# Earlier issue of the first score unit through the denominator bank, finer query waits on the tensor engine, and a reordered prologue and tail

A Trainium2 kernel in raw Bass, reviewed for correctness before it was run.

## The reference

~~~python
import numpy as np
import jax
import jax.numpy as jnp
def _softmax(x, axis=-1):
    return jax.nn.softmax(x, axis=axis)
def _gelu(x):
    return jax.nn.gelu(x, approximate=True)
def _silu(x):
    return jax.nn.silu(x)
def _sigmoid(x):
    return jax.nn.sigmoid(x)
def _layernorm(x, axis=-1, eps=1e-05):
    m = jnp.mean(x, axis=axis, keepdims=True)
    v = jnp.var(x, axis=axis, keepdims=True)
    return (x - m) / jnp.sqrt(v + eps)
def _scatter_add(tgt, idx, src, axis=0):
    return tgt.at[idx].add(src)
def _segment_sum(src, seg, n):
    return jax.ops.segment_sum(src, seg, n)
kernel_name = 'mk_flamingo_gated_d1_seqx_r2_40905b'
def setup_inputs(seed: int=0):
    np.random.seed(seed)
    _w = jnp.asarray
    def _rec_inputs():
        import jax
        import jax.numpy as jnp
        _rk = jax.random.key(seed)
        x = -0.0002928 + 1 * jax.random.normal(jax.random.fold_in(_rk, 1), (4, 2048, 512), jnp.float32)
        _lenS = 2048 - jax.random.randint(jax.random.fold_in(_rk, 7), (4,), 0, max(1, 2048 // 4) + 1, jnp.int32)
        _lenS2 = 154 - jax.random.randint(jax.random.fold_in(_rk, 8), (4,), 0, max(1, 154 // 4) + 1, jnp.int32)
        _ctx_1024P = jax.random.normal(jax.random.fold_in(_rk, 11), (4, 16, 512), jnp.float32)
        _ctx_1024c = jax.random.dirichlet(jax.random.fold_in(_rk, 511), 0.3 * jnp.ones((16,), jnp.float32), (4, 154))
        _ctx_1024t = jnp.einsum('bsk,bkd->bsd', _ctx_1024c, _ctx_1024P)
        _ctx_1024t = _ctx_1024t * jax.lax.rsqrt(jnp.mean(jnp.square(_ctx_1024t)) + 1e-12) * 0.953939
        ctx_1024 = 4.13588e-05 + 0.999923 * (_ctx_1024t + 0.3 * jax.random.normal(jax.random.fold_in(_rk, 611), (4, 154, 512), jnp.float32))
        _g = jax.random.normal(jax.random.fold_in(_rk, 9001), (2, 1), jnp.float32)
        _g = jnp.sign(_g) * jnp.maximum(jnp.abs(_g), 1.0) + (_g == 0) * 1.0
        g_xattn = _g[0]
        g_ffn = _g[1]
        return (x, ctx_1024, g_xattn, g_ffn)
    x, ctx_1024, g_xattn, g_ffn = _rec_inputs()
    def _L0_xattn_setup():
        import jax, jax.numpy as jnp
        import numpy as np
        D_MODEL = 512
        N_HEADS = 16
        D_HEAD = D_MODEL // N_HEADS
        key = jax.random.key(seed)
        ks = jax.random.split(key, 6)
        query = jax.random.normal(ks[0], (2, 1024, D_MODEL), dtype=jnp.float32)
        context = jax.random.normal(ks[1], (2, 2048, D_MODEL), dtype=jnp.float32)
        s = 1.0 / np.sqrt(D_MODEL)
        Wq = jax.random.normal(ks[2], (D_MODEL, D_MODEL), dtype=jnp.float32) * s
        Wk = jax.random.normal(ks[3], (D_MODEL, D_MODEL), dtype=jnp.float32) * s
        Wv = jax.random.normal(ks[4], (D_MODEL, D_MODEL), dtype=jnp.float32) * s
        Wo = jax.random.normal(ks[5], (D_MODEL, D_MODEL), dtype=jnp.float32) * s
        return {'query': query, 'context': context, 'Wq': Wq, 'Wk': Wk, 'Wv': Wv, 'Wo': Wo}
    _L0_xattn_all = _L0_xattn_setup()
    _L0_xattn_in = {k: v for k, v in _L0_xattn_all.items() if k in ('Wq', 'Wk', 'Wv', 'Wo')}
    del _L0_xattn_all
    def _L0_ffn_setup():
        import jax, jax.numpy as jnp
        import numpy as np
        DIM = 512
        def _reference_tuple_inner(x, W_r, W_k, W_v, mu_r, mu_k):
            B, T, C = x.shape
            x_prev = jnp.concatenate([jnp.zeros((B, 1, C), x.dtype), x[:, :-1, :]], axis=1)
            xr = mu_r * x + (1.0 - mu_r) * x_prev
            xk = mu_k * x + (1.0 - mu_k) * x_prev
            r = jax.nn.sigmoid(jnp.einsum('btc,dc->btd', xr, W_r))
            k = jnp.einsum('btc,dc->btd', xk, W_k)
            k_act = jnp.square(jax.nn.relu(k))
            out = r * jnp.einsum('btc,dc->btd', k_act, W_v)
            new_state = x[:, -1, :]
            return (out, new_state)
        key = jax.random.key(seed)
        ks = jax.random.split(key, 6)
        B, T, C = (8, 1024, DIM)
        x = jax.random.normal(ks[0], (B, T, C), dtype=jnp.float32)
        s = 1.0 / np.sqrt(C)
        W_r = jax.random.uniform(ks[1], (C, C), jnp.float32, -s, s)
        W_k = jax.random.uniform(ks[2], (C, C), jnp.float32, -s, s)
        W_v = jax.random.uniform(ks[3], (C, C), jnp.float32, -s, s)
        mu_r = jax.random.uniform(ks[4], (C,), jnp.float32)
        mu_k = jax.random.uniform(ks[5], (C,), jnp.float32)
        return {'x': x, 'W_r': W_r, 'W_k': W_k, 'W_v': W_v, 'mu_r': mu_r, 'mu_k': mu_k}
    _L0_ffn_all = _L0_ffn_setup()
    _L0_ffn_in = {k: v for k, v in _L0_ffn_all.items() if k in ('W_r', 'W_k', 'W_v', 'mu_r', 'mu_k')}
    del _L0_ffn_all
    return {'x': x, 'ctx_1024': ctx_1024, 'g_xattn': g_xattn, 'g_ffn': g_ffn, 'L0_xattn_Wq': _L0_xattn_in['Wq'], 'L0_xattn_Wk': _L0_xattn_in['Wk'], 'L0_xattn_Wv': _L0_xattn_in['Wv'], 'L0_xattn_Wo': _L0_xattn_in['Wo'], 'L0_ffn_W_r': _L0_ffn_in['W_r'], 'L0_ffn_W_k': _L0_ffn_in['W_k'], 'L0_ffn_W_v': _L0_ffn_in['W_v'], 'L0_ffn_mu_r': _L0_ffn_in['mu_r'], 'L0_ffn_mu_k': _L0_ffn_in['mu_k']}
def reference(x, ctx_1024, g_xattn, g_ffn, L0_xattn_Wq, L0_xattn_Wk, L0_xattn_Wv, L0_xattn_Wo, L0_ffn_W_r, L0_ffn_W_k, L0_ffn_W_v, L0_ffn_mu_r, L0_ffn_mu_k):
    import jax
    import jax.numpy as jnp
    def _L0_xattn_ref(query, context, Wq, Wk, Wv, Wo):
        import jax, jax.numpy as jnp
        import numpy as np
        D_MODEL = 512
        N_HEADS = 16
        D_HEAD = D_MODEL // N_HEADS
        B, T_q, D = query.shape
        T_c = context.shape[1]
        Q = (query @ Wq.T).reshape(B, T_q, N_HEADS, D_HEAD)
        K = (context @ Wk.T).reshape(B, T_c, N_HEADS, D_HEAD)
        V = (context @ Wv.T).reshape(B, T_c, N_HEADS, D_HEAD)
        scale = jnp.sqrt(jnp.asarray(D_HEAD, dtype=query.dtype))
        scores = jnp.einsum('bqhd,bkhd->bhqk', Q, K) / scale
        attn = jax.nn.softmax(scores, axis=-1)
        out = jnp.einsum('bhqk,bkhd->bqhd', attn, V).reshape(B, T_q, D)
        return out @ Wo.T
    def _L0_ffn_ref(x, W_r, W_k, W_v, mu_r, mu_k):
        import jax, jax.numpy as jnp
        import numpy as np
        DIM = 512
        def _reference_tuple_inner(x, W_r, W_k, W_v, mu_r, mu_k):
            B, T, C = x.shape
            x_prev = jnp.concatenate([jnp.zeros((B, 1, C), x.dtype), x[:, :-1, :]], axis=1)
            xr = mu_r * x + (1.0 - mu_r) * x_prev
            xk = mu_k * x + (1.0 - mu_k) * x_prev
            r = jax.nn.sigmoid(jnp.einsum('btc,dc->btd', xr, W_r))
            k = jnp.einsum('btc,dc->btd', xk, W_k)
            k_act = jnp.square(jax.nn.relu(k))
            out = r * jnp.einsum('btc,dc->btd', k_act, W_v)
            new_state = x[:, -1, :]
            return (out, new_state)
        return _reference_tuple_inner(x, W_r, W_k, W_v, mu_r, mu_k)[0]
    x = x + jnp.tanh(g_xattn[0]) * _L0_xattn_ref(_layernorm(x, axis=-1), ctx_1024, L0_xattn_Wq, L0_xattn_Wk, L0_xattn_Wv, L0_xattn_Wo)
    x = x + jnp.tanh(g_ffn[0]) * _L0_ffn_ref(_layernorm(x, axis=-1), L0_ffn_W_r, L0_ffn_W_k, L0_ffn_W_v, L0_ffn_mu_r, L0_ffn_mu_k)
    return x
_drawn_inputs = setup_inputs
def setup_inputs(seed=0):
    import zlib
    import numpy as np
    out = dict(_drawn_inputs(seed))
    spreads = {}
    factors = {'L0_ffn_W_r': 3.328, 'L0_ffn_mu_r': 7.489}
    for name, (base, spread) in spreads.items():
        noise = np.random.default_rng([zlib.crc32(name.encode()), seed]).standard_normal(out[name].shape)
        drawn = base * np.exp(spread * noise) if base else spread * noise
        out[name] = jnp.asarray(drawn.astype(out[name].dtype))
    for name, factor in factors.items():
        out[name] = (out[name] * factor).astype(out[name].dtype)
    return out
~~~

## The kernel before

This version passed the check below.

Parts that the change does not touch are left out, as marked.

~~~python
from contextlib import ExitStack
import concourse.bass as bass
from concourse import mybir
F32 = mybir.dt.float32
F32R = mybir.dt.float32r
F16 = mybir.dt.float16
ALU = mybir.AluOpType
ACT = mybir.ActivationFunctionType
AX = mybir.AxisListType
HI, LO = 0, 1
PRODUCTS = ((HI, HI), (HI, LO), (LO, HI))
def flamingo_block(nc, x, ctx_tokens, g_xattn, g_ffn, Wq, Wk, Wv, Wo, W_r, W_k, W_v, mu_r, mu_k, out):
    B, T, D = x.shape
    S = ctx_tokens.shape[1]
    H = 16
    DH = D // H
    P = 128
    C = D // P
    G = H // 4
    N = 512
    TT = N // P
    BLOCKS = B * T // N
    PER_BATCH = T // N
    TAIL = 32
    OVER = P + TAIL - S
    SCALE = float(DH) ** -0.5
    EPS = 1e-5
# ... lines 28 to 30 left out
    k_scratch = nc.dram_tensor("k_scratch", [B, P, 2, G, P], F32, kind="Internal").ap()
    kt_scratch = nc.dram_tensor("kt_scratch", [P, 2, G, B * TAIL], F32, kind="Internal").ap()
    v_scratch = nc.dram_tensor("v_scratch", [B, P, 2, D], F16, kind="Internal").ap()
    vt_scratch = nc.dram_tensor("vt_scratch", [B, TAIL, 2, D], F16, kind="Internal").ap()
    with ExitStack() as ctx:
        def sb(name, shape, dt):
            return ctx.enter_context(nc.sbuf_tensor(name, shape, dt))
        def psum(name):
            return ctx.enter_context(nc.psum_tensor(name, [P, 512], F32))
        def sem(name):
            return ctx.enter_context(nc.semaphore(name))
# ... lines 42 to 81 left out
        diff = (th[:, :], xa[:, 1, :], xa[:, 2, :], tmp[:, 1, :])
        xk32 = (ring[:, C * X2W:C * X2W + N], ring[:, C * X2W + N:C * X2W + 2 * N], xa[:, 0, :], tmp[:, 0, :])
        s_bank = [psum(f"s_bank{n}") for n in range(3)]
        o_bank, d_bank = psum("o_bank"), psum("d_bank")
        g_bank = [psum(f"g_bank{n}") for n in range(3)]
        ident_ready, heads_ready, tails_ready, mask_ready, consts_ready = (
# ... lines 88 to 113 left out
        xT_done, xT_hi, xT_lo = sem("xT_done"), sem("xT_hi"), sem("xT_lo")
        q_done, q_hi, q_copied, q_lo = sem("q_done"), sem("q_hi"), sem("q_copied"), sem("q_lo")
        max_done = sem("max_done")
        reduced = sem("reduced")
        mm_ready, mT_done, mT_ready = sem("mm_ready"), sem("mT_done"), sem("mT_ready")
        scores_done = sem("scores_done")
        p_hi, p_full, p_lo = sem("p_hi"), sem("p_full"), sem("p_lo")
        av_done = sem("av_done")
        recip_ready, attn32_ready = sem("recip_ready"), sem("attn32_ready")
        attn_hi, attn_lo = sem("attn_hi"), sem("attn_lo")
        wo_done, x1_ready = sem("wo_done"), sem("x1_ready")
        x2_done, x2_ready = sem("x2_done"), sem("x2_ready")
        x2_first, carry_ready = sem("x2_first"), sem("carry_ready")
        diff_ready = sem("diff_ready")
        xk_mixed, xk_hi = sem("xk_mixed"), sem("xk_hi")
        xr_mixed, xr_hi = sem("xr_mixed"), sem("xr_hi")
        xk_lo, xr_lo = ([sem(n + "_lo12"), sem(n + "_lo03")] for n in ("xk", "xr"))
        k_done, relu_ready, k2_ready, k2_hi, k2_lo = (sem(n) for n in ("k_done", "relu_ready", "k2_ready", "k2_hi", "k2_lo"))
        r_done, th_ready, v_done, u_ready, out_ready = (sem(n) for n in ("r_done", "th_ready", "v_done", "u_ready", "out_ready"))
        WO_BANK, Q_BANK = (0, 1, 2, 1), (2, 0, 1, 2)
        K_BANK, R_BANK, V_BANK = (0, 1, 2, 0), (1, 0, 2, 1), (2, 1, 0, 2)
        SCORE_UNITS, MAX_UNITS = G * 5, TT * G + TT
        score_bank = [s_bank[(m + 1) % 3] for m in range(SCORE_UNITS)]
        max_bank = [s_bank[(SCORE_UNITS + n) % 3] for n in range(MAX_UNITS)]
        xT_bank = s_bank + [g_bank[0]]
        x2_bank = [(o_bank, d_bank)[t % 2] for t in range(TT)]
        mT_bank = o_bank
        KV_LOADS = 13
        early = ((Wk, buf1), (Wv, buf2), (Wq, WqT))
        late = ((Wo, WoT), (W_k, WkT2), (W_r, WrT), (W_v, WvT2))
        weights = early + late
        EARLY_UNITS, ALL_UNITS = C * len(early), C * len(weights)
        ring_nat = ring[:, 0:C * D].rearrange("p (c n) -> p c n", c=C)
        def late_units(n):
            return range(EARLY_UNITS + 3 * n, min(EARLY_UNITS + 3 * n + 3, ALL_UNITS))
        def nat_place(u):
            return u % 8 if u < EARLY_UNITS else u % 4
        def nat(u):
            place = nat_place(u)
            return x1[:, place, :] if place < 4 else ring_nat[:, place - 4, :]
        def nat_loads(u):
            return sum(nat_place(v) == nat_place(u) for v in range(u + 1))
        ctx_nat = ring[:, C * D:C * D + 2 * D].rearrange("p (m n) -> p m n", m=2)
        ctx_bank = (o_bank, d_bank)
        TILES, COLUMN = (1, 2, 2), (0, 2 * P, 0)
        FIRST_TILE, FIRST_UNIT = (0, 1, 3), (0, G + 1, 2 * G + 3)
        KV_UNITS = 3 * G + 5
# ... lines 161 to 166 left out
        def wait_lo(eng, pair, i, c):
            later(eng, pair[c in (0, 3)], 2 * i + 1 + c // 2)
        def later(eng, semaphore, value):
            if not isinstance(value, int) or value > 0:
                eng.wait_ge(semaphore, value)
        @block.sync
        def _(sp):
# ... lines 174 to 220 left out
            for n, m in enumerate((mu_r, mu_k)):
                sp.dma_start(mu[:, n, :], m.rearrange("(c p) -> p c", p=P), allow_slow_non_contiguous=True).then_inc(small_loaded, 16)
            for t in range(3):
                load_xa(0, t)
# ... lines 225 to 239 left out
            def step(i, ffn, pre):
                if pre:
                    sp.wait_ge(xT_done, (i + 1) * TT)
                    wait_lo(sp, xk_lo, i - 1, 2)
                    load_xa(i + 1, 0)
                    wait_lo(sp, xr_lo, i - 1, 2)
# ... lines 246 to 266 left out
            for t in range(TT):
                sp.wait_ge(out_stored[t], 16 * BLOCKS)
        @block.gpsimd
        def _(pool):
# ... lines 271 to 313 left out
            def difference(i, c):
                if c == 0:
                    pool.wait_ge(x2_ready, i * TT + TT)
                    pool.wait_ge(x2_first, i + 1)
                    later(pool, out_ready, i * TT)
                if c == 3:
                    pool.wait_ge(p_lo, (i + 1) * SCORE_UNITS)
                nc.gpsimd.tensor_tensor(diff[c], x2[:, c, 1:N + 1], x2[:, c, 0:N], ALU.subtract).then_inc(diff_ready, 1)
            def mix_low(i, dst, c, src, hi_ready, lo_ready):
                pool.wait_ge(hi_ready, i * C + c + 1)
                nc.gpsimd.tensor_tensor(dst[:, LO, c, :], src[c], dst[:, HI, c, :].bitcast(F32), ALU.subtract).then_inc(lo_ready[0], 1)
            def q_low(i, g):
                pool.wait_ge(q_copied, i * G + g + 1)
                nc.gpsimd.tensor_tensor(buf4[:, LO, g, :], tmp[:, 0, :], buf4[:, HI, g, :].bitcast(F32), ALU.subtract).then_inc(q_lo, 1)
            def k2_low(i, c):
                pool.wait_ge(k2_hi, i * C + c + 1)
                nc.gpsimd.tensor_tensor(buf1[:, LO, c, :], k2[c % 2], buf1[:, HI, c, :].bitcast(F32), ALU.subtract).then_inc(k2_lo, 1)
            def attn_low(i, g):
                pool.wait_ge(attn_hi, i * G + g + 1)
                nc.gpsimd.tensor_tensor(buf3[:, LO, g, :], tmp[:, 0, :], buf3[:, HI, g, :].bitcast(F32), ALU.subtract).then_inc(attn_lo, 1)
            for t in range(TT):
                norm(0, 0, t)
            for g in range(G):
                q_low(0, g)
            def step(i, ffn, pre):
# ... lines 339 to 359 left out
                for c in (1, 2):
                    mix_low(i, buf3, c, xk32, xk_hi, xk_lo)
            step(0, False, True)
            with pool.Fori(1, BLOCKS - 1) as i:
                step(i, True, True)
            step(BLOCKS - 1, True, False)
            for c in (1, 2):
                mix_low(BLOCKS - 1, buf2, c, diff, xr_hi, xr_lo)
            for c in range(C):
                k2_low(BLOCKS - 1, c)
        @block.scalar
        def _(act):
# ... lines 372 to 376 left out
            def ctx_high(item):
                for m in range(TILES[item]):
                    col = COLUMN[item] + P * m
                    act.wait_ge(ctx_transposed, FIRST_TILE[item] + m + 1)
                    if item == 2:
                        act.wait_ge(kv_done, G + 1)
                    high(buf3[:, HI, :, col:col + P], ctx_bank[m][:, :].rearrange("p (c n) -> p c n", c=C), ctx_hi)
            def keys_high(item):
                width = P * TILES[item]
                for g in range(G):
                    u = FIRST_UNIT[item] + g
                    act.wait_ge(kv_done, u + 1)
                    if item == 2:
                        act.wait_ge(kv_stored[0], 32)
                    high(buf4[:, HI, g, COLUMN[item]:COLUMN[item] + width], s_bank[u % 3][:, 0:width], kv_hi)
            def values_high(item):
                for m in range(TILES[item]):
                    u = FIRST_UNIT[item] + G + m
                    act.wait_ge(kv_done, u + 1)
                    if item == 0:
                        act.wait_ge(mask_ready, 1)
                        nc.scalar.activation(v_place(0, 0)[:, HI, :], s_bank[u % 3][:, :], ACT.Copy, scale=mask[:, :]).then_inc(kv_hi, 1)
                    else:
                        if item == 2:
                            act.wait_ge(kv_stored[1], 64)
                        high(v_place(item, m)[:, HI, :], s_bank[u % 3][:, :], kv_hi)
            for u in range(2 * C):
                weight_high(u)
            ctx_high(0)
            keys_high(0)
            ctx_high(1)
            values_high(0)
            for u in range(2 * C, EARLY_UNITS):
                weight_high(u)
            def norm1(i, t, first=False):
                act.wait_ge(norm_ready[0], i * TT + t + 1)
                nc.scalar.activation(x_tile(t, first), x_tile(t, first), ACT.Identity, bias=nb[:, 0, t:t + 1],
                                     scale=rstd[:, 0, t:t + 1]).then_inc(xn1_ready, 1)
            for t in range(TT):
                norm1(0, t, True)
            act.wait_ge(small_loaded, 64)
            nc.scalar.activation(gate_tanh[:, 0:2], gate[:, 0:2], ACT.Tanh).then_inc(gates_ready, 1)
            keys_high(1)
            ctx_high(2)
            values_high(1)
            keys_high(2)
            values_high(2)
            def norm2(i, t, pre):
                if t >= 2:
                    act.wait_ge(x2_done, i * TT + t - 1)
                elif pre:
                    act.wait_ge(xT_done, (i + 1) * TT + t + 2)
                act.wait_ge(norm_ready[1], i * TT + t + 1)
                nc.scalar.activation(xa[:, 1 + t % 2, :], x1[:, t, :], ACT.Identity, bias=nb[:, 1, t:t + 1],
                                     scale=rstd[:, 1, t:t + 1]).then_inc(xn2_ready, 1)
            def xT_high(i, t):
                act.wait_ge(xT_done, i * TT + t + 1)
                later(act, v_done, (i - 1) * TT)
                high(buf1[:, HI, :, P * t:P * t + P], xT_bank[t][:, :].rearrange("p (c n) -> p c n", c=C), xT_hi)
            def q_high(i, g):
                act.wait_ge(q_done, i * G + g + 1)
                high(buf4[:, HI, g, :], g_bank[Q_BANK[g]][:, :], q_hi)
                if g:
                    act.wait_ge(q_lo, i * G + g)
                else:
                    later(act, attn_lo, i * G)
                high(tmp[:, 0, :], g_bank[Q_BANK[g]][:, :], q_copied)
            def k_relu(i, c):
# ... lines 445 to 449 left out
                else:
                    wait_lo(act, xk_lo, i, 3)
                nc.scalar.activation(k2[c % 2], g_bank[K_BANK[c]][:, :], ACT.Relu).then_inc(relu_ready, 1)
            def k_square(i, c):
# ... lines 454 to 462 left out
            def exps(i, g, n):
                u = i * 5 * G + 5 * g + n
                bank = score_bank[5 * g + n]
                act.wait_ge(scores_done, u + 1)
                if n == 0:
                    if g == 0:
                        wait_lo(act, xk_lo, i - 1, 0)
                        wait_lo(act, xk_lo, i - 1, 1)
                        later(act, xr_mixed, i * C)
                    later(act, av_done, i * G + g)
                nc.scalar.activation(pq[:, n, HI, :], bank[:, :], ACT.Exp, scale=SCALE).then_inc(p_hi, 1)
                m = 5 * g + n
# ... lines 475 to 489 left out
            def x2_copy(i, t):
# ... lines 491 to 493 left out
                nc.scalar.activation(x2[:, :, 1 + P * t:1 + P * t + P],
                                     x2_bank[t][:, :].rearrange("p (c n) -> p c n", c=C), ACT.Copy).then_inc(x2_ready, 1)
            def mix_high(i, dst, c, src, mixed_ready, hi_ready):
                act.wait_ge(mixed_ready, i * C + c + 1)
# ... lines 498 to 509 left out
            def step(i, ffn, pre):
# ... lines 511 to 576 left out
                for c in range(C):
                    mix_high(i, buf3, c, xk32, xk_mixed, xk_hi)
            step(0, False, True)
            with act.Fori(1, BLOCKS - 1) as i:
                step(i, True, True)
            step(BLOCKS - 1, True, False)
            for c in range(C):
                mix_high(BLOCKS - 1, buf2, c, diff, xr_mixed, xr_hi)
            for c in range(C):
                relu_squared(BLOCKS - 1, c)
            for t in range(TT):
                tanh_r(BLOCKS - 1, t)
        @block.vector
        def _(dve):
# ... lines 591 to 594 left out
            def weight_low(units):
                for u in units:
                    dve.wait_ge(w_hi, u + 1)
                    wT, cols = weights[u // C][1], slice(P * (u % C), P * (u % C) + P)
                    low(wT[:, LO, :, cols], g_bank[u % 3][:, :].rearrange("p (c n) -> p c n", c=C), wT[:, HI, :, cols], w_lo)
            def ctx_low(item):
                for m in range(TILES[item]):
                    cols = slice(COLUMN[item] + P * m, COLUMN[item] + P * m + P)
                    dve.wait_ge(ctx_hi, FIRST_TILE[item] + m + 1)
                    low(buf3[:, LO, :, cols], ctx_bank[m][:, :].rearrange("p (c n) -> p c n", c=C), buf3[:, HI, :, cols], ctx_lo)
            def keys_low(item):
                cols = slice(COLUMN[item], COLUMN[item] + P * TILES[item])
                for g in range(G):
                    u = FIRST_UNIT[item] + g
                    dve.wait_ge(kv_hi, u + 1)
                    low(buf4[:, LO, g, cols], s_bank[u % 3][:, 0:P * TILES[item]], buf4[:, HI, g, cols], kv_lo)
            def values_low(item):
                for m in range(TILES[item]):
                    u, v = FIRST_UNIT[item] + G + m, v_place(item, m)
                    dve.wait_ge(kv_hi, u + 1)
                    if item == 0:
                        nc.vector.scalar_tensor_tensor(v[:, LO, :], s_bank[u % 3][:, :], mask[:, :], v[:, HI, :],
                                                       ALU.mult, ALU.subtract).then_inc(kv_lo, 1)
                    else:
                        nc.vector.tensor_tensor(v[:, LO, :], s_bank[u % 3][:, :], v[:, HI, :], ALU.subtract).then_inc(kv_lo, 1)
            def moments(which, i, t, src):
                n = i * TT + t + 1
                nc.vector.bn_stats(stats[:, which, t, :], src).then_inc(bn_ready[which], 1)
                dve.wait_ge(bn_ready[which], n)
                nc.vector.tensor_tensor(nm[:, which, t:t + 1], stats[:, which, t, 1:2], stats[:, which, t, 4:5], ALU.add).then_inc(sum_ready[which], 1)
                nc.vector.bn_aggr(mv[:, which, t, :], stats[:, which, t, :]).then_inc(aggr_ready[which], 1)
                dve.wait_ge(aggr_ready[which], n)
                dve.wait_ge(sum_ready[which], n)
                nc.vector.tensor_scalar(nm[:, which, t:t + 1], nm[:, which, t:t + 1], -0.5, None, ALU.mult).then_inc(mean_ready[which], 1)
            def moments1(i, t, first=False):
                dve.wait_ge(xa_loaded[t], 16 * (i + 1))
                moments(0, i, t, x_tile(t, first))
            weight_low(range(2 * C))
            dve.wait_ge(tails_ready, 1)
            nc.vector.reduce_max(mask[:, :], mx[:, 0, 0:B], AX.X).then_inc(mask_ready, 1)
            ctx_low(0)
            keys_low(0)
            ctx_low(1)
            values_low(0)
            weight_low(range(2 * C, EARLY_UNITS))
            for t in range(TT):
                moments1(0, t, True)
            keys_low(1)
            ctx_low(2)
            values_low(1)
            keys_low(2)
            values_low(2)
            dve.wait_ge(gates_ready, 1)
            nc.vector.tensor_scalar(gate[:, 2:3], gate_tanh[:, 0:1], 1.0, None, ALU.mult).then_inc(dve_small, 1)
            nc.vector.tensor_scalar(gate[:, 3:4], gate_tanh[:, 1:2], 0.5, None, ALU.mult).then_inc(dve_small, 1)
            dve.wait_ge(dve_small, 3)
            dve.wait_ge(consts_ready, 1)
            dve.wait_ge(small_loaded, 64)
            def xT_low(i, t):
                dve.wait_ge(xT_hi, i * TT + t + 1)
                cols = slice(P * t, P * t + P)
                src = xT_bank[t][:, :].rearrange("p (c n) -> p c n", c=C)
                nc.vector.tensor_tensor(buf1[:, LO, :, cols], src, buf1[:, HI, :, cols].bitcast(F32), ALU.subtract).then_inc(xT_lo, 1)
            def reduce_max(i, n):
                if n == 0:
                    later(dve, mT_done, i)
                dve.wait_ge(max_done, i * MAX_UNITS + n + 1)
                g, t = n // (TT + 1), n % (TT + 1)
                if t < TT:
                    nc.vector.reduce_max(mm[:, t, 4 * g:4 * g + 4], max_bank[n][:, :].rearrange("p (h s) -> p h s", h=4), AX.X).then_inc(reduced, 1)
                else:
                    nc.vector.reduce_max(mx[:, :, 4 * g:4 * g + 4], max_bank[n][:, :].rearrange("p (t h s) -> p t h s", t=TT, h=4), AX.X).then_inc(reduced, 1)
            def whole_max(i):
                dve.wait_ge(reduced, (i + 1) * MAX_UNITS)
                nc.vector.tensor_tensor(mm[:, :, 0:H], mm[:, :, 0:H], mx[:, :, :], ALU.max).then_inc(mm_ready, 1)
            def p_low(i, g, n):
                dve.wait_ge(p_full, i * 5 * G + 5 * g + n + 1)
                nc.vector.tensor_tensor(pq[:, n, LO, :], p32[(5 * g + n) % 2], pq[:, n, HI, :], ALU.subtract).then_inc(p_lo, 1)
            def attend(i, g):
                dve.wait_ge(av_done, i * G + g + 1)
                if g:
                    dve.wait_ge(attn_lo, i * G + g)
                nc.vector.reciprocal(tmp[:, 0, :], d_bank[:, :]).then_inc(recip_ready, 1)
                dve.wait_ge(recip_ready, i * G + g + 1)
                nc.vector.tensor_tensor(tmp[:, 0, :], o_bank[:, :], tmp[:, 0, :], ALU.mult).then_inc(attn32_ready, 1)
# ... lines 680 to 691 left out
            def first_column(i):
                dve.wait_ge(av_done, (i + 1) * G)
                dve.wait_ge(p_lo, (i + 1) * 5 * G)
                later(dve, carry_ready, i)
                nc.vector.tensor_scalar(x2[:, :, 0], carry[:, :], flag[:, bass.ds(i, 1)], None, ALU.mult).then_inc(x2_first, 1)
            def keep_carry(i):
                dve.wait_ge(x2_ready, (i + 1) * TT)
                dve.wait_ge(x2_first, i + 1)
                nc.vector.tensor_copy(carry[:, :], x2[:, :, N]).then_inc(carry_ready, 1)
            def mix_k(i, c, pre):
                dve.wait_ge(diff_ready, i * C + c + 1)
                if c == 2 and pre:
                    dve.wait_ge(xT_done, (i + 2) * TT)
                if c == 3:
                    dve.wait_ge(*((q_lo, (i + 2) * G) if pre else (attn_lo, (i + 1) * G)))
                nc.vector.scalar_tensor_tensor(xk32[c], diff[c], mu[:, 1, c:c + 1], x2[:, c, 0:N], ALU.mult, ALU.add).then_inc(xk_mixed, 1)
            def mix_r(i, c):
                dve.wait_ge(xk_mixed, i * C + c + 1)
                nc.vector.scalar_tensor_tensor(diff[c], diff[c], mu[:, 0, c:c + 1], x2[:, c, 0:N], ALU.mult, ALU.add).then_inc(xr_mixed, 1)
            def mix_low(i, dst, c, src, hi_ready, lo_ready):
                dve.wait_ge(hi_ready, i * C + c + 1)
                low(dst[:, LO, c, :], src[c], dst[:, HI, c, :], lo_ready[1])
            def xk(i, pre):
                for c in range(3):
                    mix_k(i, c, pre)
                mix_low(i, buf3, 0, xk32, xk_hi, xk_lo)
                mix_k(i, 3, pre)
                mix_low(i, buf3, 3, xk32, xk_hi, xk_lo)
            def xr(i):
                for c in range(C):
                    mix_r(i, c)
                for c in (0, 3):
                    mix_low(i, buf2, c, diff, xr_hi, xr_lo)
            for t in range(TT):
                xT_low(0, t)
            for n in range(MAX_UNITS):
                reduce_max(0, n)
            whole_max(0)
            def step(i, ffn, pre):
                if ffn:
                    xr(i - 1)
                else:
                    weight_low(late_units(0))
                for n in range(5):
                    p_low(i, 0, n)
                if not ffn:
                    weight_low(late_units(1))
                if ffn:
# ... lines 740 to 767 left out
                if pre:
                    for n in range(MAX_UNITS):
                        reduce_max(i + 1, n)
                    whole_max(i + 1)
                keep_carry(i)
                xk(i, pre)
            step(0, False, True)
            with dve.Fori(1, BLOCKS - 1) as i:
                step(i, True, True)
            step(BLOCKS - 1, True, False)
            xr(BLOCKS - 1)
            for t in range(TT):
                output(BLOCKS - 1, t)
        @block.tensor
        def _(pe):
# ... lines 783 to 804 left out
            def ctx_transposes(item):
                pe.wait_ge(ctx_loaded, 16 * (B, B + 2, B + 4)[item])
                later(pe, ctx_lo, FIRST_TILE[item])
                for m in range(TILES[item]):
                    transposed(ctx_bank[m], [ctx_nat[:, m, cols(c)] for c in range(C)]).then_inc(ctx_transposed, 1)
            def keys(item):
                first, width = COLUMN[item], P * TILES[item]
                pe.wait_ge(ctx_lo, FIRST_TILE[item] + TILES[item])
                for g in range(G):
                    u = FIRST_UNIT[item] + g
                    later(pe, kv_lo, u - 2)
                    product(s_bank[u % 3][:, 0:width], lambda s, c: buf1[:, s, c, cols(g)],
                            lambda m, c: buf3[:, m, c, first:first + width], C).then_inc(kv_done, 1)
            def context_values(item):
                for m in range(TILES[item]):
                    u, rows = FIRST_UNIT[item] + G + m, slice(COLUMN[item] + P * m, COLUMN[item] + P * m + P)
                    pe.wait_ge(kv_lo, u - 2)
                    product(s_bank[u % 3][:, :], lambda s, c: buf3[:, s, c, rows], lambda m, c: buf2[:, m, c, :],
                            C).then_inc(kv_done, 1)
            pe.wait_ge(ident_ready, 1)
# ... lines 825 to 839 left out
            def maximum(i, n):
# ... lines 841 to 845 left out
                if n >= 3:
                    pe.wait_ge(reduced, i * MAX_UNITS + n - 2)
                else:
                    later(pe, p_full, i * SCORE_UNITS)
                bank = max_bank[n]
                if t < TT:
                    ins = nc.tensor.matmul(bank[:, :], buf4[:, HI, g, cols(t)], k_pad[:, HI, g, :, :].rearrange("p j s -> p (j s)"),
                                           start=True, stop=True)
                else:
                    for e in range(TT):
                        ins = nc.tensor.matmul(bank[:, cols(e)], buf4[:, HI, g, cols(e)],
                                               k_tail[:, HI, g, :, :].rearrange("p j s -> p (j s)"), start=True, stop=True)
                ins.then_inc(max_done, 1)
            def query(i, g):
                def before(c):
                    n = (TT + 1) * (g - 1) + c - 1
                    if n >= 0:
                        maximum(i, n)
                if g == 0:
                    pe.wait_ge(xT_lo, (i + 1) * TT)
                product(g_bank[Q_BANK[g]][:, :], lambda s, c: WqT[:, s, c, cols(g)], lambda m, c: buf1[:, m, c, :], C,
                        before).then_inc(q_done, 1)
                before(C)
            def maxima_left(i):
                for n in range((TT + 1) * (G - 1) - 1, MAX_UNITS):
                    maximum(i, n)
            def maxima_transposed(i):
                pe.wait_ge(mm_ready, i + 1)
                later(pe, x2_ready, i * TT - 1)
                transposed(mT_bank, [mm[:, t, :] for t in range(TT)]).then_inc(mT_done, 1)
            def score(i, g, n):
                for k, (s, q) in enumerate(PRODUCTS):
                    keys = k_pad[:, s, g, n, :] if n < 4 else k_tail[:, s, g, :, :].rearrange("p j s -> p (j s)")
                    nc.tensor.matmul(score_bank[5 * g + n][:, :], keys, buf4[:, q, g, :], start=k == 0, stop=False)
            def less_maximum(g, n):
                if n < 4:
                    shift = negsel[:, 4 * g + n, 0:1].to_broadcast([P, P])
                else:
                    shift = negsel[:, 4 * g:4 * g + 4, :].rearrange("p h s -> p (h s)")
                nc.tensor.matmul(score_bank[5 * g + n][:, :], shift, mT[:, :], start=False, stop=True).then_inc(scores_done, 1)
            def first_scores(i):
                pe.wait_ge(q_lo, (i + 1) * G)
                for n in range(3):
                    if n == 2:
                        maxima_transposed(i)
                    pe.wait_ge(reduced, (i + 1) * MAX_UNITS - 2 + n)
                    score(i, 0, n)
                pe.wait_ge(mT_ready, i + 1)
                for n in range(3):
                    less_maximum(0, n)
            def scores(i, g, units):
                for n in units:
                    pe.wait_ge(p_full, i * SCORE_UNITS + 5 * g + n - 2)
                    score(i, g, n)
                    less_maximum(g, n)
            def values(i, g):
                pe.wait_ge(p_lo, i * SCORE_UNITS + 5 * g + 5)
                later(pe, attn32_ready, i * G + g)
                if g == 0:
                    later(pe, x2_ready, i * TT)
                for n in range(2):
                    for k, (s, q) in enumerate(PRODUCTS):
                        for j in range(4):
                            v = v_main[:, s, DH * (4 * g + j):DH * (4 * g + j + 1)] if n == 0 else v_tail[:, s, g, j, :]
                            nc.tensor.matmul(o_bank[DH * j:DH * j + DH, :], v, pq[:, 4 if n else j, q, :],
                                             start=(n, k) == (0, 0), stop=(n, k) == (1, 2))
                for n in range(2):
                    for q in (HI, LO):
                        for j in range(4):
                            one = ones_main[:, :] if n == 0 else ones_tail[:, j, :]
                            ins = nc.tensor.matmul(d_bank[DH * j:DH * j + DH, :], one, pq[:, 4 if n else j, q, :],
                                                   start=(n, q) == (0, HI), stop=(n, q) == (1, LO))
                ins.then_inc(av_done, 1)
            def project(i, t):
                def whole(c):
                    if t == 0:
                        pe.wait_ge(attn_lo, i * G + c + 1)
                product(g_bank[WO_BANK[t]][:, :], lambda s, c: buf3[:, s, c, cols(t)], lambda m, c: WoT[:, m, c, :], C, whole).then_inc(wo_done, 1)
            def x2_transposed(i, t):
                pe.wait_ge(xn2_ready, i * TT + t + 1)
                if t < 2:
                    pe.wait_ge(attn32_ready, (i + 1) * G)
                else:
                    pe.wait_ge(x2_ready, i * TT + t - 1)
                transposed(x2_bank[t], [xa[:, 1 + t % 2, cols(c)] for c in range(C)]).then_inc(x2_done, 1)
            def ffn_k(i, outs, queries=True):
                for c in outs:
                    if c == 3:
# ... lines 934 to 936 left out
                for e in range(C):
                    wait_lo(pe, xk_lo, i, e)
                    for c in outs:
                        for n, (s, m) in enumerate(PRODUCTS):
                            ins = nc.tensor.matmul(g_bank[K_BANK[c]][:, :], WkT2[:, s, e, cols(c)], buf3[:, m, e, :],
                                                   start=(e, n) == (0, 0), stop=(e, n) == (C - 1, len(PRODUCTS) - 1))
                        if e == C - 1:
                            ins.then_inc(k_done, 1)
            def ffn_r(i, t):
                if t == 0:
                    wait_lo(pe, xr_lo, i, 2)
                    wait_lo(pe, xr_lo, i, 3)
                pe.wait_ge(*((relu_ready, i * C + 2), (relu_ready, i * C + 4), (u_ready, i * TT + 1), (u_ready, i * TT + 2))[t])
                product(g_bank[R_BANK[t]][:, :], lambda s, c: buf2[:, s, c, cols(t)], lambda m, c: WrT[:, m, c, :], C).then_inc(r_done, 1)
            def ffn_v(i, t):
                if t == 0:
                    pe.wait_ge(k2_lo, (i + 1) * C)
                pe.wait_ge(*((relu_ready, i * C + 3), (th_ready, i * TT + 1), (th_ready, i * TT + 2), (th_ready, i * TT + 3))[t])
                product(g_bank[V_BANK[t]][:, :], lambda s, c: buf1[:, s, c, cols(t)], lambda m, c: WvT2[:, m, c, :], C).then_inc(v_done, 1)
            pe.wait_ge(kv_lo, KV_UNITS)
            pe.wait_ge(w_lo, EARLY_UNITS)
            for t in range(TT):
                xT(0, t, True)
            for g in range(G):
                if g == 3:
                    pe.wait_ge(q_copied, 1)
                query(0, g)
            maxima_left(0)
            def step(i, ffn, pre):
                if not ffn:
                    weights_transposed(late_units(0))
                first_scores(i)
                if ffn:
                    ffn_k(i - 1, (0, 1, 2))
                scores(i, 0, (3, 4))
                if ffn:
                    ffn_k(i - 1, (3,))
                else:
                    weights_transposed(late_units(1))
                for g in range(1, G):
                    scores(i, g, (0, 1, 2))
                    values(i, g - 1)
                    if ffn:
                        ffn_r(i - 1, g - 1)
                    scores(i, g, (3, 4))
                    if ffn:
                        ffn_v(i - 1, g - 1)
                    else:
                        weights_transposed(late_units(1 + g))
                if ffn:
                    ffn_r(i - 1, TT - 1)
                values(i, G - 1)
                if ffn:
                    ffn_v(i - 1, TT - 1)
                else:
                    weights_transposed(late_units(1 + G))
# ... lines 993 to 1005 left out
                    project(i, t)
                x2_transposed(i, 0)
                x2_transposed(i, 1)
                for g in range(G):
                    if pre:
                        pe.wait_ge(*((x1_ready, i * TT + 3), (xT_lo, (i + 2) * TT), (x1_ready, i * TT + 4), (q_copied, (i + 1) * G + 1))[g])
                        query(i + 1, g)
                    if g < 2:
                        x2_transposed(i, 2 + g)
                if pre:
                    maxima_left(i + 1)
            step(0, False, True)
            with pe.Fori(1, BLOCKS - 1) as i:
                step(i, True, True)
            step(BLOCKS - 1, True, False)
            pe.wait_ge(x1_ready, BLOCKS * TT)
            ffn_k(BLOCKS - 1, (0, 1, 2), queries=False)
            ffn_k(BLOCKS - 1, (3,))
            for t in range(TT):
                ffn_r(BLOCKS - 1, t)
                ffn_v(BLOCKS - 1, t)
NAMES = ("x", "ctx_1024", "g_xattn", "g_ffn", "L0_xattn_Wq", "L0_xattn_Wk", "L0_xattn_Wv", "L0_xattn_Wo",
         "L0_ffn_W_r", "L0_ffn_W_k", "L0_ffn_W_v", "L0_ffn_mu_r", "L0_ffn_mu_k")
def kernel(**inputs):
    import numpy as np
    import concourse.bacc as bacc
    from concourse.bass_utils import run_bass_kernel_spmd
    nc = bacc.Bacc("TRN2", target_bir_lowering=False, num_devices=1)
    arrays, args = {}, []
    for name in NAMES:
        a = np.ascontiguousarray(inputs[name])
        arrays[f"in_{name}"] = a
        args.append(nc.dram_tensor(f"in_{name}", a.shape, mybir.dt.from_np(a.dtype), kind="ExternalInput").ap())
    out = nc.dram_tensor("out_0", arrays["in_x"].shape, F32, kind="ExternalOutput").ap()
    flamingo_block(nc, *args, out)
    return run_bass_kernel_spmd(nc, [arrays], core_ids=[0]).results[0]["out_0"]
~~~

## The change

The change shortens the gap between a block's maxima and its first exponentials. Score unit 0 moves to `d_bank`, which is idle at that point, so it can be issued among the last maxima. Four units of head group 0 are then ready when the transposed maximum arrives. The single wait for all four split queries becomes one wait per group. The prologue lets the key and context splits run before the layer-norm moments and the mask reduction, and the last block's mix and FFN products are reordered to keep the engines fed.

~~~diff
--- before.py
+++ after.py
@@ -132,9 +132,9 @@
         r_done, th_ready, v_done, u_ready, out_ready = (sem(n) for n in ("r_done", "th_ready", "v_done", "u_ready", "out_ready"))
         WO_BANK, Q_BANK = (0, 1, 2, 1), (2, 0, 1, 2)
         K_BANK, R_BANK, V_BANK = (0, 1, 2, 0), (1, 0, 2, 1), (2, 1, 0, 2)
         SCORE_UNITS, MAX_UNITS = G * 5, TT * G + TT
-        score_bank = [s_bank[(m + 1) % 3] for m in range(SCORE_UNITS)]
+        score_bank = [d_bank] + [s_bank[m % 3] for m in range(1, SCORE_UNITS)]
         max_bank = [s_bank[(SCORE_UNITS + n) % 3] for n in range(MAX_UNITS)]
         xT_bank = s_bank + [g_bank[0]]
         x2_bank = [(o_bank, d_bank)[t % 2] for t in range(TT)]
         mT_bank = o_bank
@@ -411,14 +411,14 @@
             def norm1(i, t, first=False):
                 act.wait_ge(norm_ready[0], i * TT + t + 1)
                 nc.scalar.activation(x_tile(t, first), x_tile(t, first), ACT.Identity, bias=nb[:, 0, t:t + 1],
                                      scale=rstd[:, 0, t:t + 1]).then_inc(xn1_ready, 1)
-            for t in range(TT):
-                norm1(0, t, True)
             act.wait_ge(small_loaded, 64)
             nc.scalar.activation(gate_tanh[:, 0:2], gate[:, 0:2], ACT.Tanh).then_inc(gates_ready, 1)
             keys_high(1)
             ctx_high(2)
+            for t in range(TT):
+                norm1(0, t, True)
             values_high(1)
             keys_high(2)
             values_high(2)
             def norm2(i, t, pre):
@@ -629,19 +629,19 @@
             def moments1(i, t, first=False):
                 dve.wait_ge(xa_loaded[t], 16 * (i + 1))
                 moments(0, i, t, x_tile(t, first))
             weight_low(range(2 * C))
+            ctx_low(0)
+            keys_low(0)
             dve.wait_ge(tails_ready, 1)
             nc.vector.reduce_max(mask[:, :], mx[:, 0, 0:B], AX.X).then_inc(mask_ready, 1)
-            ctx_low(0)
-            keys_low(0)
             ctx_low(1)
             values_low(0)
             weight_low(range(2 * C, EARLY_UNITS))
+            keys_low(1)
+            ctx_low(2)
             for t in range(TT):
                 moments1(0, t, True)
-            keys_low(1)
-            ctx_low(2)
             values_low(1)
             keys_low(2)
             values_low(2)
             dve.wait_ge(gates_ready, 1)
@@ -711,11 +711,15 @@
             def mix_low(i, dst, c, src, hi_ready, lo_ready):
                 dve.wait_ge(hi_ready, i * C + c + 1)
                 low(dst[:, LO, c, :], src[c], dst[:, HI, c, :], lo_ready[1])
             def xk(i, pre):
-                for c in range(3):
-                    mix_k(i, c, pre)
-                mix_low(i, buf3, 0, xk32, xk_hi, xk_lo)
+                mix_k(i, 0, pre)
+                if not pre:
+                    mix_low(i, buf3, 0, xk32, xk_hi, xk_lo)
+                mix_k(i, 1, pre)
+                mix_k(i, 2, pre)
+                if pre:
+                    mix_low(i, buf3, 0, xk32, xk_hi, xk_lo)
                 mix_k(i, 3, pre)
                 mix_low(i, buf3, 3, xk32, xk_hi, xk_lo)
             def xr(i):
                 for c in range(C):
@@ -868,8 +872,12 @@
                 before(C)
             def maxima_left(i):
                 for n in range((TT + 1) * (G - 1) - 1, MAX_UNITS):
                     maximum(i, n)
+                    if n == MAX_UNITS - 4:
+                        pe.wait_ge(q_lo, i * G + 1)
+                        later(pe, x2_ready, i * TT)
+                        score(i, 0, 0)
             def maxima_transposed(i):
                 pe.wait_ge(mm_ready, i + 1)
                 later(pe, x2_ready, i * TT - 1)
                 transposed(mT_bank, [mm[:, t, :] for t in range(TT)]).then_inc(mT_done, 1)
@@ -883,18 +891,18 @@
                 else:
                     shift = negsel[:, 4 * g:4 * g + 4, :].rearrange("p h s -> p (h s)")
                 nc.tensor.matmul(score_bank[5 * g + n][:, :], shift, mT[:, :], start=False, stop=True).then_inc(scores_done, 1)
             def first_scores(i):
-                pe.wait_ge(q_lo, (i + 1) * G)
-                for n in range(3):
-                    if n == 2:
-                        maxima_transposed(i)
-                    pe.wait_ge(reduced, (i + 1) * MAX_UNITS - 2 + n)
+                for n in (1, 2):
+                    pe.wait_ge(reduced, (i + 1) * MAX_UNITS - 3 + n)
                     score(i, 0, n)
+                maxima_transposed(i)
+                score(i, 0, 3)
                 pe.wait_ge(mT_ready, i + 1)
-                for n in range(3):
+                for n in range(4):
                     less_maximum(0, n)
             def scores(i, g, units):
+                pe.wait_ge(q_lo, i * G + g + 1)
                 for n in units:
                     pe.wait_ge(p_full, i * SCORE_UNITS + 5 * g + n - 2)
                     score(i, g, n)
                     less_maximum(g, n)
@@ -967,9 +975,9 @@
                     weights_transposed(late_units(0))
                 first_scores(i)
                 if ffn:
                     ffn_k(i - 1, (0, 1, 2))
-                scores(i, 0, (3, 4))
+                scores(i, 0, (4,))
                 if ffn:
                     ffn_k(i - 1, (3,))
                 else:
                     weights_transposed(late_units(1))
@@ -1020,11 +1028,10 @@
             step(BLOCKS - 1, True, False)
             pe.wait_ge(x1_ready, BLOCKS * TT)
             ffn_k(BLOCKS - 1, (0, 1, 2), queries=False)
             ffn_k(BLOCKS - 1, (3,))
-            for t in range(TT):
-                ffn_r(BLOCKS - 1, t)
-                ffn_v(BLOCKS - 1, t)
+            for part, t in ((ffn_r, 0), (ffn_r, 1), (ffn_v, 0), (ffn_v, 1), (ffn_r, 2), (ffn_v, 2), (ffn_r, 3), (ffn_v, 3)):
+                part(BLOCKS - 1, t)
 NAMES = ("x", "ctx_1024", "g_xattn", "g_ffn", "L0_xattn_Wq", "L0_xattn_Wk", "L0_xattn_Wv", "L0_xattn_Wo",
          "L0_ffn_W_r", "L0_ffn_W_k", "L0_ffn_W_v", "L0_ffn_mu_r", "L0_ffn_mu_k")
 def kernel(**inputs):
     import numpy as np
~~~

## The check

The check is the build for the chip, then a run in the instruction-level simulator with its race detector on. The run must end, and the outputs must be finite and agree with the reference within bounds. The ways it can end:

A. it passes
B. a data race: two accesses to the same memory (SBUF, PSUM or DRAM) that nothing orders, a PSUM bank conflict among them
C. a semaphore race: a wait that different increments can meet, or an increment or clear that is not ordered with a wait and can change what the wait sees
D. deadlock or hang: instructions wait on each other for ever, whether the build finds the cycle, the simulator stops, or the run times out
E. NaN or inf turns up in an output or on the way
F. wrong values: finite, but they differ from the reference by more than the check allows
G. a read of memory that was never written or still holds another tile's data, or an access out of bounds
H. the build refuses the kernel: no space, an operand or instruction that the hardware rules do not allow, or a check of the builder such as low-precision accumulation
I. the chip stops the program with an error

## The review, before the run

Constants: G = C = TT = 4, BLOCKS = 16, SCORE_UNITS = MAX_UNITS = 20.

**Score banks, safe.** The last maxima are 17 in `s_bank[1]`, 18 in `s_bank[2]` and 19 in `s_bank[0]`. Units 1 and 2 wait for `reduced` at 18 and 19 within the block. Unit 3 in `s_bank[0]` follows `maxima_transposed`, whose `mm_ready` implies 20. From unit 4 on the spacing is three, so `p_full` at `5 * g + n - 2` covers the earlier reader. The next block's xT transposes are in lines not shown. They reuse `s_bank`, but come after `values(i, 3)`, which waited for every `p_lo`.

**`d_bank`, safe.**
- Score 0 of block i follows `later(pe, x2_ready, i * TT)`, so the x2 copies of block i-1 have left the bank. In the prologue `kv_lo` covers `ctx_low`.
- `values(i, 0)` rewrites the bank after `p_lo` 20i+5, hence after both exponentials of unit 0.
- The accumulation group stays open while other banks are written, and nothing else starts in `d_bank`.

**Deadlock, none found.** Before the new waits PE has issued every query and x2 transpose that ACT needs. Maxima of g = 3 presumably wait for `q_hi`, which already implies two `q_lo`. `scores_done` still rises in unit order 0 to 3.

**Split queries in `buf4`, safe.** Group 0 waits for `i * G + 1`, and `scores` waits for `i * G + g + 1`.

**`g_bank`, probably safe.** The removed wait also implied that ACT had copied all queries out. The `queries=True` argument of `ffn_k` suggests its own `q_copied` wait in lines not shown.

**Prologue, safe.** ACT and DVE move the norm work to the same place, after `ctx_high(2)` and `ctx_low(2)`. `keys_low(0)` does not need the mask, and `values_high(0)` still waits for `mask_ready`.

**Tail, safe.** In the order r0 r1 v0 v1 r2 v2 r3 v3, each bank reuse has its wait: r2 takes bank 2 after u 1, and v2 takes bank 0 after th 2. In `xk` with `pre` false, the moved `mix_low` needs only the first `xk_hi`.

**`tmp[:, 0, :]`, least trusted.** ACT writes the full-precision query there (`q_copied`). Pool reads it in `q_low`. DVE overwrites it in `attend` with `nc.vector.reciprocal(tmp[:, 0, :], d_bank[:, :])`. `attend` waits for `av_done`, and only `if g:` for `attn_lo`, so with g = 0 nothing local orders it after `q_low(i, 3)`.

Before the change PE supplied that order: `first_scores` waited for `q_lo` (i+1)·G before any `av_done` of the block. Now PE reaches `values(i, 0)` after `scores(i, 1, (0, 1, 2))`, having waited only for `i * G + 2`.

For i ≥ 1 DVE is covered by itself. `mix_k(i - 1, 3, True)` waited for `q_lo` (i-1+2)·G = (i+1)·G at the end of the previous step.

For i = 0 there is no previous `xk`. The chain into `attend(0, 0)` is:
- `av_done` 1, from PE with `q_lo` ≥ 2, `p_full` 5 and `p_lo` 5;
- ACT's `q_high(0, 3)`, which waits for `q_lo` 3 before its copy.

That orders Pool's reads for groups 0 to 2. The read for group 3 is the fourth `q_lo`, and PE first asks for 4 at `scores(0, 3, …)`, after `values(0, 0)`. The next Pool work that ACT consumes is the norm of block 1. Its DVE moments come after `p_low(0, 0, 4)`, too late to feed this chain.

In time the read surely ends first, so the values would be right. A detector that counts required increments still sees a Pool read and a DVE write of the same bytes with no path between them. Only a hidden wait for `q_lo` 4, for example in `weights_transposed`, would close it. The natural wait there is `q_copied`, which does not.

**Numerics:** the same products and sums, with no new dtype or shape.

Chances: A 34, B 54, C 2, D 4, E 1, F 2, G 1, H 1, I 1.

Forecast: B.

## The result

The version failed with a data race.

~~~text
RaceCondition: Single-core race (core 0)
WRITE(tmp) without proper synchronization with prior op READ(tmp) which is Pool instruction #41, but this WRITE is only synchronized with Pool instructions through #40.
Prior Instruction I-448 :  PL TensorTensor wait:S[q_copied]>=4 out=[dt.float32r@buf4_set+3584:[[4096, 128], [1, 512]]] in=[dt.float32@tmp_set:[[1024, 128], [1, 512]], dt.float32@buf4_set+1536:[[4096, 128], [1, 512]]] op=AluOpType.subtract  update:S[q_lo]++1
Current Instruction I-1759 : DVE Reciprocal wait:S[av_done]>=1 out=[dt.float32@tmp_set:[[1024, 128], [1, 512]]] in=[dt.float32@d_bank_set:[[512, 128], [1, 512]]]  update:S[recip_ready]++1
~~~

## The repair

A later version passed the same check. Against the failing version:

~~~diff
--- before.py
+++ after.py
@@ -668,18 +668,20 @@
                 dve.wait_ge(reduced, (i + 1) * MAX_UNITS)
                 nc.vector.tensor_tensor(mm[:, :, 0:H], mm[:, :, 0:H], mx[:, :, :], ALU.max).then_inc(mm_ready, 1)
             def p_low(i, g, n):
                 dve.wait_ge(p_full, i * 5 * G + 5 * g + n + 1)
                 nc.vector.tensor_tensor(pq[:, n, LO, :], p32[(5 * g + n) % 2], pq[:, n, HI, :], ALU.subtract).then_inc(p_lo, 1)
             def attend(i, g):
                 dve.wait_ge(av_done, i * G + g + 1)
                 if g:
                     dve.wait_ge(attn_lo, i * G + g)
+                else:
+                    dve.wait_ge(q_lo, (i + 1) * G)
                 nc.vector.reciprocal(tmp[:, 0, :], d_bank[:, :]).then_inc(recip_ready, 1)
                 dve.wait_ge(recip_ready, i * G + g + 1)
                 nc.vector.tensor_tensor(tmp[:, 0, :], o_bank[:, :], tmp[:, 0, :], ALU.mult).then_inc(attn32_ready, 1)
             def output(i, t):
                 dve.wait_ge(th_ready, i * TT + t + 1)
                 dve.wait_ge(v_done, i * TT + t + 1)
                 nc.vector.scalar_tensor_tensor(th[:, :], th[:, :], 1.0, g_bank[V_BANK[t]][:, :], ALU.add, ALU.mult).then_inc(u_ready, 1)
                 dve.wait_ge(u_ready, i * TT + t + 1)
                 nc.vector.scalar_tensor_tensor(x1[:, t, :], th[:, :], gate[:, 3:4], x1[:, t, :], ALU.mult, ALU.add).then_inc(out_ready, 1)
~~~

## Why

**What shares the bytes.** `tmp[:, 0, :]` serves several purposes within a block, two of which matter here. `q_high` on the scalar engine copies the full query of one head group there, and Pool's `q_low` reads it to form the low part. Later DVE's `attend` reuses it for the reciprocal: `nc.vector.reciprocal(tmp[:, 0, :], d_bank[:, :])`.

**Which instructions the tool names.** The prior one waits for `S[q_copied]>=4`. In `q_low` that value is `i * G + g + 1`, so i = 0 and g = 3. Its input `buf4_set+1536` agrees, since 3 × 512 = 1536. The current one waits for `S[av_done]>=1`, which is `attend(0, 0)`.

**What used to order them.** The removed line in `first_scores`, `pe.wait_ge(q_lo, (i + 1) * G)`, held PE until `q_lo` reached 4 before any score of the block. `values(0, 0)`, whose last matmul raises `av_done`, comes later on PE. DVE's wait for `av_done` therefore carried all four Pool reads with it.

**What orders them now.** The replacement in `scores` is `pe.wait_ge(q_lo, i * G + g + 1)`. In block 0, PE runs `first_scores`, then `scores(0, 0, (4,))` with `q_lo` 1, then `scores(0, 1, (0, 1, 2))` with `q_lo` 2, then `values(0, 0)`. The wait for 4 comes with `scores(0, 3, …)`, after `values(0, 0)` and `values(0, 1)`.

The scalar engine contributes one more. `q_high(0, 3)` waits for `q_lo` 3 before its copy, and the exponentials that feed `p_full` and `p_lo` follow. The chain into `attend(0, 0)` thus carries `q_lo` 3 and no more.

The four `q_low` calls are consecutive on Pool, so the covered instruction #40 is `q_low(0, 2)` and the uncovered #41 is `q_low(0, 3)`. That is the message. `attend` itself waits for Pool only under `if g:`, so g = 0 has no Pool wait of its own.

**Later blocks.** The end of the previous step waits in `mix_k(i - 1, 3, True)` for `q_lo` (i + 1)·G on DVE. Only block 0 lacks this.

**The repair.** It adds `else:` with `dve.wait_ge(q_lo, (i + 1) * G)`. For block 0 the value is 4, reached only when `q_low(0, 3)` has completed, so the write now comes after the read. This is a true ordering on the reader's completion, so it cures the fault. For i ≥ 1 the value has already been waited for on the same engine, so the line adds nothing there. In block 0 its producer waits only for `q_copied`, which there does not depend on `attend`.

The repair changes nothing else. The move of score unit 0 to `d_bank`, the reordered prologue, the new order in `xk` and the new tail all stay, and that version passed. They are not part of this fault. The finer waits in `scores` stay too; their per-group values cover PE's own reads of the split queries.

**Not settled.** The failing run stopped at the race, so it does not show whether its values would have been right. Restoring PE's full wait before `values(i, 0)` should also restore the order, possibly at some cost in overlap; not run.

## On a chip

Nothing in the program keeps the DVE reciprocal from overwriting the query that Pool is still reading, which would spoil the low part of head group 3 in block 0. The Trainium skill's architecture overview calls unsynchronised access to the same memory by independent engines a real hazard. Between the last query product, which releases that read, and the reciprocal, the code puts the last maxima, their transpose and the exponentials of head group 0, so the read would probably finish first; no chip run is shown.

## The review in hindsight

The review was right, and its account is the one the tool gave: the fourth `q_low` of block 0 against the reciprocal of `attend(0, 0)`.

The deciding step was to ask what else the removed wait had ordered, beyond the matmul operands it stood in front of. It then counted the `q_lo` value that each path into `attend(0, 0)` still carries: 2 through PE and 3 through `q_high(0, 3)`. It also separated block 0 from the loop by finding the wait in `mix_k`, which explains why block 0 alone lacks the order.

Its remaining doubt was a possible wait for `q_lo` 4 in lines left out; the run shows there was none on this path. Its `g_bank` entry rested on a guess about hidden lines in `ffn_k`, and the pass of the repaired version supports its verdict, though not which wait supplies the order.

## What to carry to other kernels

When a wait is split, weakened or moved later, list every buffer whose reuse it ordered through other engines, and not only the operands of the instruction behind it. For each one, recount the highest semaphore value that each remaining chain of waits carries to the next writer, and compare the largest with the value the last reader raises. Do the first trip of a loop separately, because an order that comes from the end of the previous trip is missing there. Check whether a writer that reuses a scratch buffer has its own wait for the completion of each earlier access; where it has none, name the chain of waits that stands in for it.
